# A change to a kernel

A Trainium2 kernel in raw Bass. Each change is traced through the code before it is run; then its result is given, and at the end why.

## The inputs

From the reference program:

~~~python
kernel_name = 'mk_conv_attn_hybrid_d2_conv_nchw512_r2_014330'
~~~

The reference program's inputs, by name, type and shape:

~~~text
x: float32 [8, 256, 32, 32]
L0_conv_gamma: float32 [1, 256, 1, 1]
L0_conv_w_qkv: float32 [768, 256]
L0_conv_w_out: float32 [256, 256]
L0_conv_cpb_w0: float32 [64, 2]
L0_conv_cpb_b0: float32 [64]
L0_conv_cpb_w1: float32 [64, 64]
L0_conv_cpb_b1: float32 [64]
L0_conv_cpb_w2: float32 [8, 64]
L0_conv_cpb_b2: float32 [8]
L1_attn_W: float32 [256, 768]
L1_attn_b: float32 [768]
L1_ffn_gate_weight: float32 [1, 256, 8]
L1_ffn_experts: float32 [8, 256, 256]
~~~

## The kernel

This version passes the check below. Parts that the changes do not touch are left out, as marked.

~~~python
import concourse.bass as bass
from concourse import mybir
from contextlib import ExitStack
def build(nc, x, gamma, wqkv, wout, w1q, b1cols, b1v, gatew, experts, relt, cw0, cb0, cw1, cb1, cw2, cb2,
          ident, rot, etab, out):
    F32, F16 = mybir.dt.float32, mybir.dt.float16
    ALU = mybir.AluOpType
    ACT = mybir.ActivationFunctionType
    AX = mybir.AxisListType
    B, C, N = x.shape
    P = 128
    KT = C // P
    NT = N // P
    H, D = 8, C // 8
    G = H * D // P
    HG = H // G
    W = 32
    SIDE = 2 * W - 1
    ROWS = P // W
    ZU = 2 * W - ROWS
    E = gatew.shape[1]
    M = N // E
    WS = 64.0
    QS = float(D) ** -0.5
    CH = 512
    NC = N // CH
    EPS = 1e-5
    GATE_EPS = 1e-6
    SINKHORN = 8
    RC = 7 * SIDE
    NR = SIDE * SIDE // RC
    UN = NT * G
    ST_N = UN * HG
    PRING = 9
    NB = 2
    KTU = NT
    TLAG = HG + 1
    tdram = nc.dram_tensor("bias_table", [H, SIDE * SIDE], F32).ap()
    edram = nc.dram_tensor("rel_embedding_halves", [2 * D, N], F16).ap()
    qk_dram = [nc.dram_tensor(f"query_key_halves_{i}", [B, G, (4, 6)[i], P, N], F16).ap() for i in range(2)]
    v_dram = [nc.dram_tensor(f"values_{i}", [B, P, NT, C], F32).ap() for i in range(2)]
    o_dram = nc.dram_tensor("attended_halves", [B, P, 2, KT, N], F16).ap()
    x1_dram = nc.dram_tensor("tokens_after_first", [B, P, KT, N], F32).ap()
    t_dram = nc.dram_tensor("tokens_after_attention", [B, P, KT, N], F32).ap()
    h_dram = nc.dram_tensor("normed_halves", [B, P, 2, KT, N], F16).ap()
    ctx = ExitStack()
    with ctx:
        def sb(name, shape, dt):
            return ctx.enter_context(nc.sbuf_tensor(name, shape, dt))
        def sem(name):
            return ctx.enter_context(nc.semaphore(name))
# ... lines 52 to 56 left out
        idf = sb("idf", [P, P], F32)
        ones = sb("ones", [P, P], F32)
# ... lines 59 to 62 left out
        zf = bias[:, :, :].rearrange("p h z -> p (h z)")
        PS = ctx.enter_context(nc.psum_tensor("PS", [P, 8, CH], F32))
        def reset(sems):
            nums = sorted(s.num for s in sems)
            first = [n for n in nums if n - 1 not in nums]
            for a, b in zip(first, [n for n in nums if n + 1 not in nums]):
                nc.sync.sem_clear(range(a, b + 1))
            nc.all_engine_barrier()
        with ExitStack() as es:
            def ssem(name):
                return es.enter_context(nc.semaphore(name))
            w_sum = KT * (3 * C + C + 4 * C + E)
            flat = es.enter_context(nc.sbuf_tensor("set_scratch", [P, 6 * N], F32))
            w_st = es.enter_context(nc.sbuf_tensor("set_weights", [P, w_sum + 256], F32))
# ... lines 77 to 82 left out
            WL = []
# ... lines 84 to 98 left out
            NETL = 3 * NR
            @block.sync
            def _(sp):
                for dst, src in ((rel, relt), (c_w0, cw0), (c_w1, cw1), (c_w2, cw2), (c_b0, cb0), (c_b1, cb1),
                                 (c_b2, cb2)):
                    sp.dma_start(dst, src).then_inc(net_in, 16)
                sp.dma_start(gam, gamma).then_inc(g_in, 16)
                for src, _, st in WL:
                    sp.dma_start(st, src.rearrange("(k p) n -> p k n", p=P)).then_inc(w_in, 16)
                sp.dma_start(e_f, etab).then_inc(e_in, 16)
                sp.dma_start(idf[:], ident).then_inc(cst_in, 16)
                sp.dma_start(bcol[:], b1cols).then_inc(cst_in, 16)
                sp.dma_start(bvb[:], b1v.partition_broadcast(P)).then_inc(cst_in, 16)
                sp.wait_ge(e_low, 1)
                for s in range(2):
                    sp.dma_start(edram[s * D:(s + 1) * D, :], e_p[:, s, :]).then_inc(e_out, 16)
                sp.wait_ge(net_act, NETL)
                sp.dma_start(tdram, tab).then_inc(tab_out, 16)
                sp.wait_ge(tab_out, 16)
                for p in range(P):
                    a, i = divmod(p, W)
                    first = (ROWS - 1 - a) * SIDE + W - 1 - i
                    sp.dma_start(bias[p:p + 1, :, :].rearrange("p h (u j) -> p h u j", u=ZU),
                                 bass.AP(tdram.tensor, first, [[SIDE * SIDE, H], [SIDE, ZU], [1, W]]).unsqueeze(0)
                                 ).then_inc(bias_in, 16)
                sp.wait_ge(bias_in, 16 * P)
                sp.wait_ge(e_out, 32)
                sp.wait_ge(cst_in, 48)
            @block.tensor
            def _(pe):
                pe.wait_ge(net_in, 7 * 16)
                for layer, (w_, src, rows) in enumerate(((c_w0, rel, 64), (c_w1, h0, 64), (c_w2, h1, H))):
                    for c in range(NR):
                        n = layer * NR + c
                        if n >= 4:
                            pe.wait_ge(net_act, n - 3)
                        if layer:
                            pe.wait_ge(net_dve, n - NR + 1)
                        nc.tensor.matmul(PS[0:rows, n % 4, 0:RC], w_, src[:, c * RC:(c + 1) * RC],
                                         start=True, stop=True).then_inc(net_mm, 1)
            @block.scalar
            def _(act):
                for layer, (dst, b_, rows) in enumerate(((h0, c_b0, 64), (h1, c_b1, 64), (tab, c_b2, H))):
                    for c in range(NR):
                        n = layer * NR + c
                        act.wait_ge(net_mm, n + 1)
                        nc.scalar.activation(dst[:, c * RC:(c + 1) * RC], PS[0:rows, n % 4, 0:RC], ACT.Identity,
                                             bias=b_).then_inc(net_act, 1)
                act.wait_ge(e_in, 16)
                nc.scalar.copy(e_p[:, 0, :], e_f).then_inc(e_high, 1)
                for n, (_, dst, st) in enumerate(WL):
                    act.wait_ge(w_scaled, KT * (n + 1))
                    nc.scalar.copy(dst[:, 0, :, :], st).then_inc(w_high, 1)
            @block.gpsimd
            def _(pool):
                nc.gpsimd.memset(ones[:], 1.0 / C)
                nc.gpsimd.memset(eps[:], EPS)
            @block.vector
            def _(dve):
                for layer, dst in enumerate((h0, h1)):
                    for c in range(NR):
                        n = layer * NR + c
                        dve.wait_ge(net_act, n + 1)
                        v = dst[:, c * RC:(c + 1) * RC]
                        nc.vector.scalar_tensor_tensor(out=v, in0=v, scalar=0.1, in1=v, op0=ALU.mult,
                                                       op1=ALU.max).then_inc(net_dve, 1)
                dve.wait_ge(g_in, 16)
                dve.wait_ge(w_in, 16 * len(WL))
                for n, (_, dst, st) in enumerate(WL):
                    for k in range(KT):
                        if n == 0:
                            nc.vector.tensor_scalar(st[:, k, :], st[:, k, :], gam[:, k:k + 1], WS, ALU.mult,
                                                    ALU.mult).then_inc(w_scaled, 1)
                        else:
                            nc.vector.tensor_scalar(st[:, k, :], st[:, k, :], WS, None, ALU.mult).then_inc(w_scaled, 1)
                for n, (_, dst, st) in enumerate(WL):
                    dve.wait_ge(w_high, n + 1)
                    nc.vector.tensor_tensor(dst[:, 1, :, :], st, dst[:, 0, :, :], ALU.subtract)
                dve.wait_ge(e_high, 1)
                nc.vector.tensor_tensor(e_p[:, 1, :], e_f, e_p[:, 0, :], ALU.subtract).then_inc(e_low, 1)
                dve.wait_ge(cst_in, 48)
                nc.vector.tensor_scalar(bcol[:, 0:4], bcol[:, 0:4], -QS, None, ALU.mult)
# ... lines 181 to 183 left out
        def batch(dram, b):
            return dram[bass.ds(b, 1)]
        TB_ = 4
        NCH = TB_ * NC
        TT = CH // P
        def token_phase(kind):
            with ExitStack() as es:
                def ssem(name):
                    return es.enter_context(nc.semaphore(f"{name}_{kind}"))
                def tile(name, shape, dt):
                    return es.enter_context(nc.sbuf_tensor(f"{name}_{kind}", shape, dt))
                NQ = (2 * G, 3 * G, 0)[kind]
                NV = (2, 2, 0)[kind]
                NP = (0, KT, 0)[kind]
                STG = (4, 6, 0)[kind]
                wp = (wqkv_p, w1_p, gate_p)[kind]
                XR = 4
# ... lines 201 to 216 left out
                sems = [ssem(n) for n in ("full", "res", "centred", "squared", "std", "rstd_ok",
                                          "scaled", "high", "low", "q_high", "kf_ok", "qf_ok", "qs_ok", "turned",
                                          "added", "k_high", "q_low", "vals", "gated", "rot_in")]
                (full, res, centred, squared, std, rstd_ok, scaled, high, low, q_high, kf_ok,
                 qf_ok, qs_ok, turned, added, k_high, q_low, vals, gated, rot_in) = sems
                SR = 3 if kind == 2 else 2
# ... lines 223 to 225 left out
                def x_loaded(u):
                    return loaded[u % XR], 16 * (u // XR + 1)
                def is_stored(u):
                    return stored[u % SR], 32 * (u // SR + 1)
# ... lines 230 to 249 left out
                def bank(name):
                    return PS[:, at[name] % 8, :]
# ... lines 252 to 257 left out
                        def where(u):
                            return i * TB_ + u // NC, slice((u % NC) * CH, (u % NC + 1) * CH)
# ... lines 260 to 436 left out
                        def _(pool):
                            if kind != 1:
                                return
                            pool.wait_ge(rot_in, 16)
                            for s in range(NCH * G):
                                u = s // G
                                tok = slice((u % NC) * CH, (u % NC + 1) * CH)
                                pool.wait_ge(qf_ok, s + 1)
                                if s >= 2:
                                    pool.wait_ge(added, s - 1)
                                nc.gpsimd.tensor_tensor(rf[:, s % 2, :], qf[:, s % 2, :], rots[:, 0, tok],
                                                        ALU.mult).then_inc(turned, 1)
                                pool.wait_ge(qs_ok, s + 1)
                                nc.gpsimd.tensor_tensor(qsf[:, s % 2, :], qsf[:, s % 2, :], rots[:, 1, tok],
                                                        ALU.mult).then_inc(turned, 1)
# ... lines 452 to 523 left out
        def attention_phase(layer):
            with ExitStack() as es:
                def ssem(name):
                    return es.enter_context(nc.semaphore(f"{name}_a{layer}"))
                def tile(name, shape, dt):
                    return es.enter_context(nc.sbuf_tensor(f"{name}_a{layer}", shape, dt))
                NS = (2, 3)[layer]
                stacks = tile("stacks", [P, 2, NS, HG, N], F16)
                V = tile("V", [P, NB, NT, C], F32)
# ... lines 533 to 541 left out
                    res_ = tile("res", [P, NB, 2, KT, N], F16)
                else:
                    res_ = tile("res", [P, NB, KT, N], F32)
# ... lines 545 to 547 left out
                NU = NB * UN
                NTL = NU * HG
                LK = NU * KTU
                NG = NB * G
                TG = NT * HG
                LOADS = 16 * (8 if layer == 0 else 10)
                sems = [ssem(n) for n in ("stk0", "stk1", "v_in0", "v_in1", "x_in", "full", "nmx", "exps", "t_full", "ev_act", "ev_dve",
                                          "weighed", "rs1", "rs", "spread", "rb_copy", "of", "fin", "hi", "out_st")]
# ... lines 556 to 561 left out
                def load_group(sp, q, b, g):
                    src = batch(qk_dram[layer], b)[:, g].rearrange("a s (j d) n -> d (a s) j n", d=D)
                    if layer == 0:
                        moves = [(r, 0, s) for r, s in enumerate((0, 0, 1, 1))] + [(r, 1, 2 + s) for r, s in enumerate((0, 1, 0, 1))]
                    else:
                        moves = ([(r, 0, s) for r, s in enumerate((0, 0, 2, 2))] + [(0, 1, 4), (1, 1, 5)]
                                 + [(r, 2, s) for r, s in enumerate((1, 1, 3, 3))])
                    for r, st, s in moves:
                        sp.dma_start(stacks[r * D:(r + 1) * D, q % 2, st], src[:, s]).then_inc(stk[q % 2], 16)
                def load_values(sp, slot, b):
                    sp.dma_start(V[:, slot], batch(v_dram[layer], b).rearrange("a p t c -> (a p) t c")).then_inc(v_in[slot], 16)
                with nc.Block() as block:
                    @block.sync
                    def _(sp):
                        if layer == 1:
                            for q in range(2):
                                for j in range(HG):
                                    sp.dma_start(stacks[2 * D:4 * D, q, 1, j, :], edram).then_inc(x_in, 16)
                            sp.wait_ge(x_in, 16 * 2 * HG)
                        load_group(sp, 0, 0, 0)
                        load_values(sp, 0, 0)
                        sp.wait_ge(stk0, LOADS)
                        sp.wait_ge(v_in0, 16)
                reset(sems)
                with nc.Fori(0, B // NB) as i_:
                    with nc.Block() as block:
                        @block.sync
                        def _(sp):
                            b0 = i_ * NB
                            if layer == 1:
                                for s in range(NB):
                                    sp.dma_start(res_[:, s], batch(x1_dram, b0 + s).rearrange("a p k n -> (a p) k n")).then_inc(x_in, 16)
                            load_group(sp, 1, b0, 1)
                            load_values(sp, 1, b0 + 1)
                            for q in range(2, NG + 1):
                                sp.wait_ge(full, (q - 1) * TG)
                                load_group(sp, q, (b0 + q // G) % B, q % G)
                                if q == G + 1:
                                    sp.wait_ge(weighed, UN * KTU)
                                    load_values(sp, 0, (b0 + NB) % B)
                            for s in range(NB):
                                dst = batch(o_dram if layer == 0 else t_dram, b0 + s)
                                sp.wait_ge(fin, (s + 1) * UN)
                                if layer == 0:
                                    sp.dma_start(dst.rearrange("a p s k n -> (a p) s k n"), res_[:, s]).then_inc(out_st, 16)
                                else:
                                    sp.dma_start(dst.rearrange("a p k n -> (a p) k n"), res_[:, s]).then_inc(out_st, 16)
                            for s in range(2):
                                sp.wait_ge(stk[s], LOADS * (NG // 2))
                            sp.wait_ge(v_in0, 16)
                            sp.wait_ge(v_in1, 16)
                            sp.wait_ge(out_st, 16 * NB)
                        @block.tensor
                        def _(pe):
                            def scores(i):
                                u, j, bb, g, t = place(i)
                                q = i // TG
                                if i % TG == 0 and q >= 1:
                                    pe.wait_ge(stk[q % 2], LOADS * ((q + 1) // 2))
                                if i >= 2:
                                    pe.wait_ge(*((nmx, i - 1) if layer == 0 else (exps, i - 1)))
                                parts = (0,) if layer == 0 else (0, 2)
                                for st in parts:
                                    for c in range(NC):
                                        last = nc.tensor.matmul(scores_ps[i % 2][:, c * CH:(c + 1) * CH],
                                                                stacks[:, q % 2, st, j, t * P:(t + 1) * P],
                                                                stacks[:, q % 2, 1, j, c * CH:(c + 1) * CH],
                                                                start=(st == 0), stop=(st == parts[-1]))
                                last.then_inc(full, 1)
                            def transposes(k):
                                u, kt = divmod(k, KTU)
                                if kt == 0:
                                    pe.wait_ge(exps, (u + 1) * HG)
                                if k >= 2:
                                    pe.wait_ge(tev[k % 2], k // 2)
                                for j in range(HG):
                                    last = nc.tensor.transpose(turned_ps[k % 2][:, j * P:(j + 1) * P],
                                                               ring[:, (u * HG + j) % PRING, kt * P:(kt + 1) * P], idf[:])
                                last.then_inc(t_full, 1)
                            def weigh(k):
                                u, kt = divmod(k, KTU)
                                _, _, bb, g, t = place(u * HG)
                                if k == UN * KTU:
                                    pe.wait_ge(v_in1, 16)
                                pe.wait_ge(tev[k % 2], k // 2 + 1)
                                if kt == 0 and u >= 2:
                                    pe.wait_ge(of, u - 1)
                                for j in range(HG):
                                    last = nc.tensor.matmul(out_ps[u % 2][j * D:(j + 1) * D, 0:P],
                                                            V[:, bb, kt, (g * HG + j) * D:(g * HG + j + 1) * D],
                                                            PTs[:, k % 3, j * P:(j + 1) * P],
                                                            start=(kt == 0), stop=(kt == KTU - 1), skip_group_check=True)
                                last.then_inc(weighed, 1)
                            def spread(u):
                                pe.wait_ge(rs, u + 1)
                                nc.tensor.matmul(out_ps[u % 2][:, P:2 * P], rsx[:, u % 2, :], idf[:], start=True,
                                                 stop=True).then_inc(spread_, 1)
                            scores(0)
                            for s in range(NTL + TLAG + 1):
                                for k in (2 * (s - TLAG), 2 * (s - TLAG) + 1):
                                    if 0 <= k < LK:
                                        transposes(k)
                                    if 0 <= k - 1 < LK:
                                        weigh(k - 1)
                                        if k % KTU == 0:
                                            spread(k // KTU - 1)
                                if s + 1 < NTL:
                                    scores(s + 1)
                        @block.scalar
                        def _(act):
                            def exponentials(i):
                                act.wait_ge(nmx, i + 1)
                                r = ring[:, i % PRING, :]
                                if layer == 1 and i >= PRING:
                                    act.wait_ge(t_full, KTU * ((i - PRING) // HG + 1))
                                nc.scalar.activation(r, r if layer == 0 else scores_ps[i % 2], ACT.Exp,
                                                     bias=nmax[:, i:i + 1], scale=-1.0,
                                                     accum_out=sums[:, i:i + 1]).then_inc(exps, 1)
                            def copy_out(k):
                                act.wait_ge(t_full, k + 1)
                                if k >= 3:
                                    act.wait_ge(weighed, k - 2)
                                nc.scalar.copy(PTs[:, k % 3, :], turned_ps[k % 2]).then_inc(ev_act, 1)
                            def copy_sums(u):
                                act.wait_ge(spread_, u + 1)
                                if u >= 2:
                                    act.wait_ge(of, u - 1)
                                nc.scalar.copy(rbs[:, u % 2, :], out_ps[u % 2][:, P:2 * P]).then_inc(rb_copy, 1)
                            for s in range(NTL + 2 * HG + 3):
                                if 1 <= s <= NTL:
                                    exponentials(s - 1)
                                k = 2 * (s - TLAG)
                                if 0 <= k < LK:
                                    copy_out(k)
                                v = s - 2 * HG - 2
                                if v >= 0 and v % HG == 0 and v // HG < NU:
                                    copy_sums(v // HG)
                        @block.gpsimd
                        def _(pool):
                            if layer == 1:
                                return
                            for u in range(NU):
                                _, _, bb, g, t = place(u * HG)
                                tok = slice(t * P, (t + 1) * P)
                                pool.wait_ge(of, u + 1)
                                nc.gpsimd.tensor_copy(res_[:, bb, 0, g, tok], oF[:, u % 2, :]).then_inc(hi, 1)
                                pool.wait_ge(hi, u + 1)
                                nc.gpsimd.tensor_tensor(res_[:, bb, 1, g, tok], oF[:, u % 2, :], res_[:, bb, 0, g, tok],
                                                        ALU.subtract).then_inc(fin, 1)
                        @block.vector
                        def _(dve):
                            def row_max(i):
                                u, j, bb, g, t = place(i)
                                dve.wait_ge(full, i + 1)
                                if layer == 0:
                                    if i >= PRING:
                                        dve.wait_ge(t_full, KTU * ((i - PRING) // HG + 1))
                                    z = (ZU - W - ROWS * t) * W
                                    nc.vector.tensor_tensor_reduce(
                                        out=ring[:, i % PRING, :], in0=scores_ps[i % 2], in1=bias[:, g * HG + j, z:z + N],
                                        scale=-1.0, scalar=3.0e38, op0=ALU.add, op1=ALU.min,
                                        accum_out=nmax[:, i:i + 1]).then_inc(nmx, 1)
                                else:
                                    nc.vector.tensor_reduce(nmax[:, i:i + 1], scores_ps[i % 2], AX.X,
                                                            ALU.min).then_inc(nmx, 1)
                            def copy_out(k):
                                dve.wait_ge(t_full, k + 1)
                                if k >= 3:
                                    dve.wait_ge(weighed, k - 2)
                                nc.vector.tensor_copy(PTs[:, k % 3, :], turned_ps[k % 2]).then_inc(ev_dve, 1)
                            def reciprocals(u):
                                dve.wait_ge(exps, (u + 1) * HG)
                                nc.vector.reciprocal(rsum[:, u % 2, :], sums[:, u * HG:(u + 1) * HG]).then_inc(rs1, 1)
                                dve.wait_ge(rs1, u + 1)
                                if u >= 2:
                                    dve.wait_ge(spread_, u - 1)
                                nc.vector.tensor_copy(rsx[:, u % 2, :].rearrange("p (j d) -> p j d", j=HG),
                                                      rsum[:, u % 2, :].unsqueeze(2).broadcast_to([P, HG, D])).then_inc(rs, 1)
                            def finish(u):
                                _, _, bb, g, t = place(u * HG)
                                tok = slice(t * P, (t + 1) * P)
                                dve.wait_ge(rb_copy, u + 1)
                                dve.wait_ge(weighed, (u + 1) * KTU)
                                if layer == 0 and u >= 2:
                                    dve.wait_ge(fin, u - 1)
                                nc.vector.tensor_tensor(oF[:, u % 2, :], out_ps[u % 2][:, 0:P], rbs[:, u % 2, :],
                                                        ALU.mult).then_inc(of, 1)
                                if layer == 1:
                                    dve.wait_ge(of, u + 1)
                                    dve.wait_ge(x_in, 16 * NB)
                                    nc.vector.tensor_tensor(res_[:, bb, g, tok], res_[:, bb, g, tok], oF[:, u % 2, :],
                                                            ALU.add).then_inc(fin, 1)
                            for s in range(NTL + 2 * HG + 4):
                                if s < NTL:
                                    row_max(s)
                                if s >= TLAG and (s - TLAG) % HG == 0 and (s - TLAG) // HG < NU:
                                    reciprocals((s - TLAG) // HG)
                                k = 2 * (s - TLAG) + 1
                                if 0 <= k < LK:
                                    copy_out(k)
                                v = s - 2 * HG - 3
                                if v >= 0 and v % HG == 0 and v // HG < NU:
                                    finish(v // HG)
                    reset(sems)
        token_phase(0)
        attention_phase(0)
        token_phase(1)
        attention_phase(1)
        token_phase(2)
        BE = B * E
        g4 = gates[:].rearrange("p (b t e) -> p b t e", b=B, t=NT)
        sc = sb("sink_scratch", [P, 9 * N], F32)[:, :]
        part = sc[:, 0:BE]
        rcp = sc[:, BE:2 * BE]
        gT = sc[0:BE, N:2 * N]
        gW = sc[0:BE, 2 * N:3 * N]
        top = sc[0:BE, 3 * N:3 * N + 8]
        mask = sc[:, 4 * N:4 * N + NT * BE]
        m4 = mask.rearrange("p (t b e) -> p b t e", t=NT, b=B)
        coef = sb("coef", [P, NT * BE], F32)[:, :]
        c4 = coef.rearrange("p (b t e) -> p b t e", b=B, t=NT)
        left = sc[:, 6 * N:6 * N + B * NT].rearrange("p (b t) -> p b t", b=B)
        tmp = sc[:, 7 * N:7 * N + B * NT].rearrange("p (b t) -> p b t", b=B)
        gT_src = sc[:, 8 * N:8 * N + NT * BE].rearrange("p (t c) -> p t c", t=NT)
        zf16 = zf.bitcast(F16)
        ex_p = zf16[:, 0:2 * KT * E * C].rearrange("p (s k n) -> p s k n", s=2, k=KT)
        ex_f = zf[:, KT * E * C:2 * KT * E * C].rearrange("p (k n) -> p k n", k=KT)
        with ExitStack() as es:
            def ssem(name):
                return es.enter_context(nc.semaphore(name))
            prt, tot, g_t, g_w, m_t, ch, ex_in, ex_s, ex_h, coef_done = (
                ssem(n) for n in ("prt", "tot", "g_t", "g_w", "m_t", "ch", "ex_in", "ex_s", "ex_h", "coef_done"))
            blk = ExitStack()
            block = blk.enter_context(nc.Block())
            @block.sync
            def _(sp):
                for k in range(KT):
                    sp.dma_start(ex_f[:, k, :].rearrange("p (e o) -> p e o", e=E),
                                 experts[:, k * P:(k + 1) * P, :].rearrange("e p o -> p e o")).then_inc(ex_in, 16)
            @block.scalar
            def _(act):
                for k in range(KT):
                    act.wait_ge(ex_in, 16 * KT)
                    nc.scalar.mul(ex_f[:, k, :], ex_f[:, k, :], WS).then_inc(ex_s, 1)
                for k in range(KT):
                    act.wait_ge(ex_s, k + 1)
                    nc.scalar.copy(ex_p[:, 0, k, :], ex_f[:, k, :]).then_inc(ex_h, 1)
            @block.gpsimd
            def _(pool):
                for k in range(KT):
                    pool.wait_ge(ex_h, k + 1)
                    nc.gpsimd.tensor_tensor(ex_p[:, 1, k, :], ex_f[:, k, :], ex_p[:, 0, k, :], ALU.subtract)
            @block.tensor
            def _(pe):
                for n in range(SINKHORN):
                    pe.wait_ge(prt, n + 1)
                    nc.tensor.matmul(PS[:, 2, 0:BE], ones[:], part, start=True, stop=True).then_inc(tot, 1)
                pe.wait_ge(g_t, 1)
                for t in range(NT):
                    last = nc.tensor.transpose(PS[0:BE, t // 4, (t % 4) * P:(t % 4 + 1) * P], gT_src[:, t, :], idf[:])
                last.then_inc(m_t, 1)
                pe.wait_ge(g_w, 1)
                for t in range(NT):
                    last = nc.tensor.transpose(PS[:, 3, t * BE:(t + 1) * BE], gW[:, t * P:(t + 1) * P], idf[0:BE, 0:BE])
                last.then_inc(m_t, 1)
            @block.vector
            def _(dve):
# ... lines 829 to 865 left out
        EJ = CH // C
        NJ = E // EJ
        FT = NB * NT
        HB = sb("f_halves", [P, NB, 2, KT, N], F16)
        TB = sb("f_tokens", [P, NB, KT, N], F32)
        cb = sb("f_coef", [P, NB * NT * E], F32)
        acc = sb("f_acc", [P, 2, C], F32)
# ... lines 873 to 875 left out
        NPB = 6
        def load_tokens(sp, s, b, signal):
            sp.dma_start(HB[:, s], batch(h_dram, b).rearrange("a p s k n -> (a p) s k n")).then_inc(signal, 16)
            sp.dma_start(TB[:, s], batch(t_dram, b).rearrange("a p k n -> (a p) k n")).then_inc(signal, 16)
        with nc.Block() as block:
            @block.sync
            def _(sp):
                load_tokens(sp, 0, 0, f_in0)
                sp.wait_ge(f_in0, 32)
        reset(fsem)
        with nc.Fori(0, B // NB) as i_:
            with nc.Block() as block:
                @block.sync
                def _(sp):
                    b0 = i_ * NB
                    load_tokens(sp, 1, b0 + 1, f_in1)
                    for s in range(NB):
                        sp.wait_ge(f_x, (s + 1) * NT)
                        sp.dma_start(batch(out, b0 + s).rearrange("a (k p) n -> (a p) k n", p=P), TB[:, s]).then_inc(f_out, 16)
                        if s == 0:
                            sp.wait_ge(f_out, 16)
                            load_tokens(sp, 0, (b0 + NB) % B, f_in0)
                    sp.wait_ge(f_in0, 32)
                    sp.wait_ge(f_out, 16 * NB)
                @block.tensor
                def _(pe):
                    def back(t):
                        pe.wait_ge(f_acc, (t + 1) * E)
                        if t >= 2:
                            pe.wait_ge(f_x, t - 1)
                        for k in range(KT):
                            last = nc.tensor.transpose(PS[:, NPB + t % 2, k * P:(k + 1) * P], acc[:, t % 2, k * P:(k + 1) * P], idf[:])
                        last.then_inc(f_t, 1)
                    for t in range(FT):
                        s_, tt = divmod(t, NT)
                        if t == NT:
                            pe.wait_ge(f_in1, 32)
                        for q in range(NJ):
                            n = t * NJ + q
                            if n >= NPB:
                                pe.wait_ge(f_acc, (n - NPB + 1) * EJ)
                            i = 0
                            for k in range(KT):
                                for s, w in ((0, 0), (0, 1), (1, 0)):
                                    last = nc.tensor.matmul(PS[:, n % NPB, :], HB[:, s_, s, k, tt * P:(tt + 1) * P],
                                                            ex_p[:, w, k, q * CH:(q + 1) * CH],
                                                            start=(i == 0), stop=(i == 3 * KT - 1))
                                    i += 1
                            last.then_inc(f_full, 1)
                            if q == 1 and t >= 1:
                                back(t - 1)
                    back(FT - 1)
                @block.vector
                def _(dve):
                    def add_back(t):
                        dve.wait_ge(f_t, t + 1)
                        s_, tt = divmod(t, NT)
                        if t == NT:
                            dve.wait_ge(f_in1, 32)
                        x_ = TB[:, s_, :, tt * P:(tt + 1) * P]
                        nc.vector.tensor_tensor(x_, x_, PS[:, NPB + t % 2, 0:C].rearrange("p (k n) -> p k n", k=KT),
                                                ALU.add).then_inc(f_x, 1)
                    nc.vector.tensor_scalar(cb[:], coef[:, bass.ds(i_ * (NB * NT * E), NB * NT * E)], 1.0 / WS, None,
                                            ALU.mult).then_inc(f_cf, 1)
                    dve.wait_ge(f_cf, 1)
                    for t in range(FT):
                        for e in range(E):
                            n = (t * E + e) // EJ
                            if e % EJ == 0:
                                dve.wait_ge(f_full, n + 1)
                            if e == 0 and t >= 2:
                                dve.wait_ge(f_t, t - 1)
                            ps = PS[:, n % NPB, (e % EJ) * C:(e % EJ + 1) * C]
                            c_e = cb[:, t * E + e:t * E + e + 1]
                            if e == 0:
                                ins = nc.vector.tensor_scalar(acc[:, t % 2, :], ps, c_e, None, ALU.mult)
                            else:
                                dve.wait_ge(f_acc, t * E + e)
                                ins = nc.vector.scalar_tensor_tensor(out=acc[:, t % 2, :], in0=ps, scalar=c_e,
                                                                     in1=acc[:, t % 2, :], op0=ALU.mult, op1=ALU.add)
                            ins.then_inc(f_acc, 1)
                            if e == 3 and t >= 1:
                                add_back(t - 1)
                    add_back(FT - 1)
            reset(fsem)
def kernel(**inputs):
# ... lines 962 to 966 left out
    B, C, HH, WW = a["x"].shape
    N, H = HH * WW, 8
    D = C // H
# ... lines 970 to 982 left out
    relt = con(np.stack([np.repeat(lr, len(r)), np.tile(lr, len(r))]))
# ... lines 984 to 986 left out
    rot = np.stack([np.tile(np.concatenate([s, s]), (128 // D, 1)), np.tile(np.concatenate([c, -c]), (128 // D, 1))],
# ... lines 988 to 1001 left out
    args = {k: nc.dram_tensor(f"in_{k}", list(v.shape), _mybir.dt.from_np(v.dtype), kind="ExternalInput").ap()
            for k, v in data.items()}
    out = nc.dram_tensor("out_0", [B, C, N], _mybir.dt.float32, kind="ExternalOutput").ap()
    build(nc, **args, out=out)
    res = _run(nc, [{f"in_{k}": v for k, v in data.items()}], core_ids=[0])
    return res.results[0]["out_0"].reshape(B, C, HH, WW)
~~~

## The check

Each version is built for the chip and then run in the instruction-level simulator with its race detector on. The run must end, and the outputs must be finite and agree with the reference within bounds. A version can fail by a data race, a semaphore race, a deadlock, NaN or inf, wrong values, a read of memory that it has not written, or a refusal by the build. The simulator fills memory that was never written with NaN and refuses most reads of bytes that still belong to an earlier tile.

## Change 1, to the kernel above

~~~diff
--- before.py
+++ after.py
@@ -763,10 +763,289 @@
                                 if v >= 0 and v % HG == 0 and v // HG < NU:
                                     finish(v // HG)
                     reset(sems)
+        def attention_keys_first():
+            with ExitStack() as es:
+                def ssem(name):
+                    return es.enter_context(nc.semaphore(f"{name}_kf"))
+                def tile(name, shape, dt):
+                    return es.enter_context(nc.sbuf_tensor(f"{name}_kf", shape, dt))
+                NB_ = 4
+                QHH, KHL, QL, KH1 = range(4)
+                LEAD = 2 * D
+                stacks = tile("stacks", [P, 2, 4, HG, N], F16)
+                V = tile("V", [P, 2, NT, C], F32)
+                res_ = tile("res", [P, 2, KT, N], F32)
+                half_min = tile("half_min", [P, HG * TT, NC], F32)
+                row_min = tile("row_min", [P, HG * TT], F32)
+                max_row = tile("max_row", [HG * TT, 2, P], F16)
+                PR = 4
+                o1, o2, o3, o4 = (HG * CH * n for n in (PR, PR + 2, 0, 0))
+                prob = zf[:, 0:o1].rearrange("p (r j n) -> p r j n", r=PR, j=HG)
+                acc = zf[:, o1:o2].rearrange("p (r j n) -> p r j n", r=2, j=HG)
+                rec = zf[:, o2:o2 + CH]
+                oS = zf[:, o2 + CH:o2 + 3 * CH].rearrange("p (r n) -> p r n", r=2)
+                max_ps = [PS[:, i, :] for i in range(2)]
+                score_ps = [PS[:, 2 + i, :] for i in range(3)]
+                out_ps = [PS[:, 5 + i, :] for i in range(2)]
+                den_ps = PS[:, 7, :]
+                UB = G * NC
+                NU = NB_ * UB
+                NG = NB_ * G
+                SU = KTU * HG
+                NS_ = NU * SU
+                MH = HG * TT * NC
+                MJ = MH + 1
+                PIECES = 4
+                LOADS = 16 * 9
+                ADDS = KTU - 1
+                sems = [ssem(n) for n in ("stk0", "stk1", "v_in0", "v_in1", "x_in0", "x_in1", "out_st0", "out_st1", "m_in0",
+                                          "m_in1", "emb_in", "fill", "max_full", "max_read", "min_ok", "full", "exps", "weighed",
+                                          "acc_pool", "acc_dve", "den", "recd", "scaled", "fin")]
+                (stk0, stk1, v_in0, v_in1, x_in0, x_in1, out_st0, out_st1, m_in0, m_in1, emb_in, fill, max_full, max_read, min_ok,
+                 full, exps, weighed, acc_pool, acc_dve, den, recd, scaled, fin) = sems
+                stk, v_in, x_in, out_st, m_in = (stk0, stk1), (v_in0, v_in1), (x_in0, x_in1), (out_st0, out_st1), (m_in0, m_in1)
+                def load_group(sp, q, b, g):
+                    src = batch(qk_dram[1], b)[:, g].rearrange("a s (j d) n -> d (a s) j n", d=D)
+                    for r, st, s in ((0, QHH, 0), (1, QHH, 0), (2, QHH, 2), (3, QHH, 2), (0, KHL, 4), (1, KHL, 5),
+                                     (0, QL, 1), (1, QL, 3), (0, KH1, 4)):
+                        sp.dma_start(stacks[r * D:(r + 1) * D, q % 2, st], src[:, s]).then_inc(stk[q % 2], 16)
+                def load_values(sp, n, b):
+                    sp.dma_start(V[:, n % 2], batch(v_dram[1], b).rearrange("a p t c -> (a p) t c")).then_inc(v_in[n % 2], 16)
+                def load_residual(sp, n, b):
+                    sp.dma_start(res_[:, n % 2], batch(x1_dram, b).rearrange("a p k n -> (a p) k n")).then_inc(x_in[n % 2], 16)
+                def queries(u):
+                    return (u // NC) % G, (u % NC) * CH
+                def move_maxima(sp, u, base):
+                    slot, first = queries(u)
+                    sp.wait_ge(max_read, base + MJ)
+                    for j in range(HG):
+                        sp.dma_start(stacks[LEAD:LEAD + 1, slot, QL, j, first:first + CH].rearrange("p (t n) -> p t n", n=P),
+                                     max_row[j * TT:(j + 1) * TT, u % 2, :].unsqueeze(0)).then_inc(m_in[u % 2], 16)
+                def max_product(pe, u, base, m):
+                    slot, first = queries(u)
+                    n = base + m
+                    if n >= 2:
+                        pe.wait_ge(max_read, n - 1)
+                    if m < MH:
+                        i, c = divmod(m, NC)
+                        j, t = divmod(i, TT)
+                        nc.tensor.matmul(max_ps[n % 2], stacks[:, slot, QHH, j, first + t * P:first + (t + 1) * P],
+                                         stacks[:, slot, KHL, j, c * CH:(c + 1) * CH], start=True,
+                                         stop=True).then_inc(max_full, 1)
+                    else:
+                        pe.wait_ge(min_ok, base // MJ + 1)
+                        nc.tensor.transpose(max_ps[n % 2][0:HG * TT, 0:P], row_min[:], idf[:]).then_inc(max_full, 1)
+                def max_reduce(dve, u, base, m):
+                    n = base + m
+                    if m == MH:
+                        dve.wait_ge(max_read, base + MH)
+                        nc.vector.tensor_reduce(row_min[:], half_min[:], AX.X, ALU.min).then_inc(min_ok, 1)
+                    dve.wait_ge(max_full, n + 1)
+                    if m < MH:
+                        i, c = divmod(m, NC)
+                        nc.vector.tensor_reduce(half_min[:, i, c:c + 1], max_ps[n % 2], AX.X, ALU.min).then_inc(max_read, 1)
+                    else:
+                        nc.vector.tensor_scalar(max_row[:, u % 2, :], max_ps[n % 2][0:HG * TT, 0:P], -1.0, None,
+                                                ALU.mult).then_inc(max_read, 1)
+                with nc.Block() as block:
+                    @block.sync
+                    def _(sp):
+                        sp.wait_ge(fill, 6)
+                        for q in range(2):
+                            for j in range(HG):
+                                sp.dma_start(stacks[2 * D:4 * D, q, KHL, j, :], edram).then_inc(emb_in, 16)
+                                sp.dma_start(stacks[D:2 * D, q, KH1, j, :], edram[0:D, :]).then_inc(emb_in, 16)
+                        load_group(sp, 0, 0, 0)
+                        load_values(sp, 0, 0)
+                        sp.wait_ge(emb_in, 16 * 4 * HG)
+                        sp.wait_ge(stk0, LOADS)
+                        sp.wait_ge(v_in0, 16)
+                        move_maxima(sp, 0, 0)
+                        sp.wait_ge(m_in0, 16 * HG)
+                    @block.tensor
+                    def _(pe):
+                        pe.wait_ge(emb_in, 16 * 4 * HG)
+                        pe.wait_ge(stk0, LOADS)
+                        for m in range(MJ):
+                            max_product(pe, 0, 0, m)
+                    @block.gpsimd
+                    def _(pool):
+                        for q in range(2):
+                            nc.gpsimd.memset(stacks[LEAD:P, q, QL], 0.0).then_inc(fill, 1)
+                            nc.gpsimd.memset(stacks[LEAD:P, q, KH1], 0.0).then_inc(fill, 1)
+                            pool.wait_ge(fill, 3 * q + 2)
+                            nc.gpsimd.memset(stacks[LEAD:LEAD + 1, q, KH1], 1.0).then_inc(fill, 1)
+                    @block.vector
+                    def _(dve):
+                        for m in range(MJ):
+                            max_reduce(dve, 0, 0, m)
+                reset(sems)
+                def max_jobs(s):
+                    t, fast = s % SU, SU - 5
+                    if t < fast:
+                        return range(MH * t // fast, MH * (t + 1) // fast)
+                    return (MH,) if t == fast else ()
+                DEN, REC, SCALE = 11, 13, 18
+                with nc.Fori(0, B // NB_) as i_:
+                    with nc.Block() as block:
+                        @block.sync
+                        def _(sp):
+                            b0 = i_ * NB_
+                            load_residual(sp, 0, b0)
+                            for u in range(NU):
+                                q, bb = u // NC, u // UB
+                                if u % NC == 0:
+                                    if q >= 1:
+                                        sp.wait_ge(full, u * SU)
+                                    load_group(sp, q + 1, (b0 + (q + 1) // G) % B, (q + 1) % G)
+                                if u % UB == 0:
+                                    if bb >= 1:
+                                        sp.wait_ge(weighed, u * KTU)
+                                    load_values(sp, bb + 1, (b0 + bb + 1) % B)
+                                    if bb >= 1:
+                                        sp.wait_ge(fin, bb * UB)
+                                        sp.dma_start(batch(t_dram, b0 + bb - 1).rearrange("a p k n -> (a p) k n"),
+                                                     res_[:, (bb - 1) % 2]).then_inc(out_st[(bb - 1) % 2], 16)
+                                    if bb >= 2:
+                                        sp.wait_ge(out_st[(bb - 1) % 2], 16 * ((bb + 1) // 2))
+                                    if bb + 1 < NB_:
+                                        if bb == 1:
+                                            sp.wait_ge(out_st[0], 16)
+                                        load_residual(sp, bb + 1, b0 + bb + 1)
+                                move_maxima(sp, u + 1, MJ * u)
+                            sp.wait_ge(fin, NU)
+                            sp.dma_start(batch(t_dram, b0 + NB_ - 1).rearrange("a p k n -> (a p) k n"),
+                                         res_[:, (NB_ - 1) % 2]).then_inc(out_st[(NB_ - 1) % 2], 16)
+                            for n in range(2):
+                                sp.wait_ge(out_st[n], 16 * (NB_ // 2))
+                                sp.wait_ge(stk[n], LOADS * (NG // 2))
+                                sp.wait_ge(v_in[n], 16 * (NB_ // 2))
+                                sp.wait_ge(m_in[n], 16 * HG * (NU // 2))
+                        @block.tensor
+                        def _(pe):
+                            def scores(s):
+                                u, (kt, j) = s // SU, divmod(s % SU, HG)
+                                slot, first = queries(u)
+                                if s % SU == 0 and u >= 1:
+                                    pe.wait_ge(m_in[u % 2], 16 * HG * ((u + 1) // 2))
+                                if s >= 3:
+                                    pe.wait_ge(exps, s - 2)
+                                for n, (k_, q_) in enumerate(((KHL, QHH), (KH1, QL))):
+                                    last = nc.tensor.matmul(score_ps[s % 3], stacks[:, slot, k_, j, kt * P:(kt + 1) * P],
+                                                            stacks[:, slot, q_, j, first:first + CH], start=(n == 0), stop=(n == 1))
+                                last.then_inc(full, 1)
+                            def maxima(s):
+                                u = s // SU
+                                for m in max_jobs(s):
+                                    if m == 0 and (u + 1) % NC == 0:
+                                        q = (u + 1) // NC
+                                        pe.wait_ge(stk[q % 2], LOADS * ((q + 1) // 2))
+                                    max_product(pe, u + 1, MJ * u, m)
+                            def weigh(n):
+                                u, kt = divmod(n, KTU)
+                                g, bb = (u // NC) % G, u // UB
+                                if kt == 0 and u % UB == 0 and bb >= 1:
+                                    pe.wait_ge(v_in[bb % 2], 16 * ((bb + 1) // 2))
+                                if kt == 0 and u >= 2:
+                                    pe.wait_ge(scaled, u - 1)
+                                pe.wait_ge(exps, HG * (n + 1))
+                                for j in range(HG):
+                                    last = nc.tensor.matmul(out_ps[u % 2][j * D:(j + 1) * D, :],
+                                                            V[:, bb % 2, kt, (g * HG + j) * D:(g * HG + j + 1) * D],
+                                                            prob[:, n % PR, j, :], start=(kt == 0), stop=(kt == KTU - 1),
+                                                            skip_group_check=True)
+                                last.then_inc(weighed, 1)
+                            def denominators(u):
+                                pe.wait_ge(acc_pool, ADDS * (u + 1))
+                                pe.wait_ge(acc_dve, ADDS * (u + 1))
+                                if u >= 1:
+                                    pe.wait_ge(recd, PIECES * u)
+                                for j in range(HG):
+                                    last = nc.tensor.matmul(den_ps[j * D:(j + 1) * D, :], ones[:, 0:D], acc[:, u % 2, j, :],
+                                                            start=True, stop=True, skip_group_check=True)
+                                last.then_inc(den, 1)
+                            for s in range(NS_ + SU):
+                                if s < NS_:
+                                    scores(s)
+                                    maxima(s)
+                                n, r = divmod(s - HG - 2, HG)
+                                if r == 0 and 0 <= n < NU * KTU:
+                                    weigh(n)
+                                if s >= SU and s % SU == DEN:
+                                    denominators(s // SU - 1)
+                        @block.scalar
+                        def _(act):
+                            for s in range(NS_):
+                                n, j = divmod(s, HG)
+                                if n >= PR and j in (0, HG - 1):
+                                    u, kt = divmod(n - PR, KTU)
+                                    if j == 0:
+                                        act.wait_ge(weighed, n - PR + 1)
+                                        act.wait_ge(acc_pool, ADDS * u + max(kt, 1))
+                                    else:
+                                        act.wait_ge(acc_dve, ADDS * u + max(kt, 1))
+                                act.wait_ge(full, s + 1)
+                                nc.scalar.activation(prob[:, n % PR, j, :], score_ps[s % 3], ACT.Exp,
+                                                     scale=-1.0).then_inc(exps, 1)
+                        def add_tile(eng, engine, n, heads, done):
+                            u, kt = divmod(n, KTU)
+                            if kt == 0:
+                                return
+                            engine.wait_ge(exps, HG * n + heads.stop)
+                            if kt == 1 and u >= 2:
+                                engine.wait_ge(den, u - 1)
+                            if kt >= 2:
+                                engine.wait_ge(done, ADDS * u + kt - 1)
+                            so_far = prob[:, (n - 1) % PR, heads, :] if kt == 1 else acc[:, u % 2, heads, :]
+                            eng.tensor_tensor(acc[:, u % 2, heads, :], so_far, prob[:, n % PR, heads, :],
+                                              ALU.add).then_inc(done, 1)
+                        @block.gpsimd
+                        def _(pool):
+                            def finish(u):
+                                bb, g = u // UB, (u // NC) % G
+                                _, first = queries(u)
+                                pool.wait_ge(scaled, u + 1)
+                                pool.wait_ge(x_in[bb % 2], 16 * (bb // 2 + 1))
+                                r = res_[:, bb % 2, g, first:first + CH]
+                                nc.gpsimd.tensor_tensor(r, r, oS[:, u % 2, :], ALU.add).then_inc(fin, 1)
+                            for n in range(NU * KTU):
+                                add_tile(nc.gpsimd, pool, n, slice(0, HG - 1), acc_pool)
+                                if n % KTU == 6 and n >= KTU:
+                                    finish(n // KTU - 1)
+                            finish(NU - 1)
+                        @block.vector
+                        def _(dve):
+                            def reciprocal(u, piece):
+                                dve.wait_ge(den, u + 1)
+                                if u >= 1:
+                                    dve.wait_ge(scaled, u)
+                                c = slice(piece * CH // PIECES, (piece + 1) * CH // PIECES)
+                                nc.vector.reciprocal(rec[:, c], den_ps[:, c]).then_inc(recd, 1)
+                            def scale_out(u):
+                                dve.wait_ge(recd, PIECES * (u + 1))
+                                dve.wait_ge(weighed, KTU * (u + 1))
+                                if u >= 2:
+                                    dve.wait_ge(fin, u - 1)
+                                nc.vector.scalar_tensor_tensor(out=oS[:, u % 2, :], in0=out_ps[u % 2], scalar=1.0 / C,
+                                                               in1=rec[:, :], op0=ALU.mult, op1=ALU.mult).then_inc(scaled, 1)
+                            for s in range(NS_ + SU):
+                                if s < NS_:
+                                    for m in max_jobs(s):
+                                        max_reduce(dve, s // SU + 1, MJ * (s // SU), m)
+                                n, r = divmod(s - HG - 1, HG)
+                                if r == 0 and 0 <= n < NU * KTU:
+                                    add_tile(nc.vector, dve, n, slice(HG - 1, HG), acc_dve)
+                                if s >= SU:
+                                    u, t = s // SU - 1, s % SU
+                                    if REC <= t < REC + PIECES:
+                                        reciprocal(u, t - REC)
+                                    if t == SCALE:
+                                        scale_out(u)
+                    reset(sems)
         token_phase(0)
         attention_phase(0)
         token_phase(1)
-        attention_phase(1)
+        attention_keys_first()
         token_phase(2)
         BE = B * E
         g4 = gates[:].rearrange("p (b t e) -> p b t e", b=B, t=NT)
~~~

### Trace

**1. The diff, hunk by hunk.**
- New function `attention_keys_first`: SBUF tiles `stacks`, `V`, `res_`, `half_min`, `row_min`, `max_row`; `prob`, `acc`, `rec`, `oS` inside `zf`; banks 0-1 `max_ps`, 2-4 `score_ps`, 5-6 `out_ps`, 7 `den_ps`; 24 semaphores; a setup block, then a loop over four batches per trip.
- The call: `attention_phase(1)` becomes `attention_keys_first()`.

**2. Numbers.** `stacks[r * D:...]` with r to 3 fills 128 partitions, so D=32, C=256, G=2, HG=4, KT=2. N=1024 (W=32), NT=KTU=8, NC=2, TT=4. Hence UB=4, NU=16, NG=8, SU=32, NS_=512, MH=32, MJ=33, ADDS=7, LOADS=144.

**3. Space.** Does `zf` hold the views? `bias` has 8·60·32 = 15360 words. `prob` ends at 8192, `acc` at 12288, `rec` at 12800, `oS` at 13824. It fits. Layer 1 never reads `bias`, and layer 0 needed all of it, so nothing made by setup can live there. Whether token_phase(1) leaves anything there for token_phase(2) lies in lines left out. The tiles are 65536+16384+16384 plus under 1 KiB, about 99 KB. Layer 0 needs stacks 32768, V 16384, res 32768 and a nine-slot ring of 36864, which is more.

**4. The arithmetic.** The old product was (q_hi,q_hi,r_hi,r_hi)·(k_hi,k_lo,e_hi,e_lo) plus the low query halves. The new one is `KHL`ᵀ`QHH` plus `KH1`ᵀ`QL`: q_lo·k_hi, r_lo·e_hi, and partition 64, a one times `max_row` = -min. The score becomes s - min(s), and `scale=-1.0` gives exp(min - s). Rounding `max_row` to fp16 shifts every key of a query alike and cancels in the division. `ones` holds 1/C, so `den` is sum/C, `rec` is C/sum, and `scalar=1.0 / C` restores the quotient. Values agree; only low-by-low terms are dropped.

**5. Setup block.** Who writes rows 64-127 of `QL` and `KH1`? GpSimd memsets, with `pool.wait_ge(fill, 3 * q + 2)` at 2 and 5 before the ones row. SP waits for 6. KH1 rows 0-31 come from the load, 32-63 from `edram[0:D, :]`; KHL rows 64-127 from `edram`. emb_in is 16 DMAs = 256 = 16·4·4. All 128 rows of each operand are written before the first matmul.

**6. Maxima pipeline.** Products n use banks n%2 and wait `max_read` n-1. For m=32 DVE waits `max_read` base+32, reduces [128,16,2] to `row_min`, and PE waits `min_ok`, then transposes to [16,128]. `max_jobs`: t=0 gives m=0; t=26 ends at 32; t=27 gives 32. DVE meets the jobs in the same steps as PE, so no cycle arises. `row_min` is rewritten only after the earlier transpose was seen through `max_full`. `max_row[:, (u+1) % 2]` was last read by the DMA for u-1, whose `m_in` PE waited for before scores of u-1; a later `max_full` carries that to DVE.

**7. The maxima DMA.** Source: `max_row[j * TT:(j + 1) * TT, u % 2, :].unsqueeze(0)`, shape [1,4,128], whose four partitions now sit in dim 1. Is this addressed rightly? The Trainium skill's DMA page warns that an SBUF-side pattern whose non-leading dim steps whole partitions builds and mis-addresses, since the partition comes from dim 0. Read that way, row 1 would begin 256 fp16 elements later in one partition, past the end of its 2·128 row. Here dim 0 has size 1, though, and the printed lines do not show whether the builder drops it, leaving [4,128] with partitions leading. The skill's engine-count rule does speak of the slowest non-size-1 dim, but that concerns k, not addressing. This stays open and is the main risk. The destination, one partition at 64, [1,4,128], stays in its row.

**8. Counts of m_in and stk.** u=1 waits m_in1≥64, u=2 m_in0≥64, u=15 m_in1≥512. Moves for u+1=1..16 give eight per semaphore, 512 each, matching the end waits. A same-semaphore move two units later follows PE's wait for the former through `max_read`. Loads q=1..8 give 4·144 each; PE at u+1=2 waits stk1≥144, at 16 stk0≥576. `load_group(q+1)` waits full≥u·32, so slot (q-1)%2 has no score reader left; its max products ran earlier still on PE. u=16 lands on slot 0, column 0, of batch b0+4, as the next trip needs.

**9. V and residual.** V slot 0 is reloaded at u=4 after weighed≥32, slot 1 at u=8 after 64, slot 0 at u=12. bb=3 waits v_in1≥32. Residual 2 waits out_st0≥16; residual 3 waits out_st1≥16 after its own store; the u=12 store waits out_st0≥32. The ends are 32 each. GpSimd's `x_in` waits are 16,16,32,32.

**10. Deadlock at u=4.** SP waits fin≥4 before `move_maxima(sp, 5, ...)`. finish(3) runs after GpSimd's tile 38, needing exps 155 and scaled≥4 (DVE step 146). PE reaches step 159 without m_in for u=5, and group 3 was issued before the wait. SP therefore resumes; it is a stall only.

**11. prob ring and accumulators.** ACT tile n at j=0 waits weighed≥n-3 and acc_pool≥7u+max(kt,1) for tile n-4; at j=3 likewise acc_dve. kt=0 tiles are consumed by the kt=1 add, hence the max. For n=4: weigh(0) is at PE step 6, and DVE add of tile 1 at step 9 needs exps 8. ACT's index 19 needs acc_dve≥1, available. `acc` slot reuse waits den≥u-1. In-place adds wait on their own previous count.

**12. Output banks and tails.** weigh kt=0 waits scaled≥u-1 for banks 5-6. The denominator waits recd≥4u for bank 7; each reciprocal waits scaled≥u before rewriting `rec`. The heads write separate quadrants, so the start flags clear only their own bits. Last trip: weigh(127) is at step 514, denominators(15) at 523, reciprocals at 525-528, scale at 530, all below 544. `oS` reuse waits fin≥u-1. Score banks wait exps≥s-2 for three slots.

**13. Operands.** GpSimd touches only SBUF. DVE takes one PSUM input at most. fp16 and fp32 matmul pairs match, with 512 columns in one bank. ACT Exp gives no bias; its default is the builder's.

**14. Weighing.** Counts, ring orders and the arithmetic close. The riskiest new access is the four-partition source under `unsqueeze(0)`. Its order closes with `sp.wait_ge(max_read, base + MJ)`; its addressing depends on the size-1 dim being harmless. The forecast is a pass, with an out-of-bounds or refused source pattern as the main alternative.

Verdict before the run: it passes the check (chance of passing: 75 in 100).

### Result

The version was refused by the build.

~~~text
ValueError: I-8725: neuron-cc cannot compile the DMA traced at kernel.py:822. Its source access pattern on max_row_kf is [[1, 1], [256, 4], [1, 128]] ([step, count] in elements, after Bass reshaped it to match the other side), starting at element 0. Dim 0 has a step of 1, but dim 0 on SB visits partitions, which are 256 elements apart in this tensor. To stay inside one partition, make that partition dim 0 with a count of 1 and put the steps in later dims, for example tile[p : p + 1, :].rearrange("o (a b) -> o a b", b=...). To visit several partitions, step a multiple of 256 elements, or issue one DMA for each step of dim 0.
  line 1285, in kernel: res = _run(nc, [{f"in_{k}": v for k, v in data.items()}], core_ids=[0])
~~~

## Trying a fix

Step 7 left this open: the source of `max_row_kf` under `.unsqueeze(0)`. The message settles it: [1, 1] leads, [256, 4] follows, so four partitions sit outside dim 0. One DMA per row keeps dim 0 on one partition; `m_in` waits then need `16 * HG * TT`. No other printed DMA source does this.

~~~diff
--- before.py
+++ after.py
@@ -819,7 +819,8 @@
                     slot, first = queries(u)
                     sp.wait_ge(max_read, base + MJ)
-                    for j in range(HG):
-                        sp.dma_start(stacks[LEAD:LEAD + 1, slot, QL, j, first:first + CH].rearrange("p (t n) -> p t n", n=P),
-                                     max_row[j * TT:(j + 1) * TT, u % 2, :].unsqueeze(0)).then_inc(m_in[u % 2], 16)
+                    for r in range(HG * TT):
+                        j, t = divmod(r, TT)
+                        sp.dma_start(stacks[LEAD:LEAD + 1, slot, QL, j, first + t * P:first + (t + 1) * P],
+                                     max_row[r:r + 1, u % 2, :]).then_inc(m_in[u % 2], 16)
                 def max_product(pe, u, base, m):
                     slot, first = queries(u)
@@ -862,5 +863,5 @@
                         sp.wait_ge(v_in0, 16)
                         move_maxima(sp, 0, 0)
-                        sp.wait_ge(m_in0, 16 * HG)
+                        sp.wait_ge(m_in0, 16 * HG * TT)
                     @block.tensor
                     def _(pe):
@@ -921,5 +922,5 @@
                                 sp.wait_ge(stk[n], LOADS * (NG // 2))
                                 sp.wait_ge(v_in[n], 16 * (NB_ // 2))
-                                sp.wait_ge(m_in[n], 16 * HG * (NU // 2))
+                                sp.wait_ge(m_in[n], 16 * HG * TT * (NU // 2))
                         @block.tensor
                         def _(pe):
@@ -928,5 +929,5 @@
                                 slot, first = queries(u)
                                 if s % SU == 0 and u >= 1:
-                                    pe.wait_ge(m_in[u % 2], 16 * HG * ((u + 1) // 2))
+                                    pe.wait_ge(m_in[u % 2], 16 * HG * TT * ((u + 1) // 2))
                                 if s >= 3:
                                     pe.wait_ge(exps, s - 2)
~~~

Both sides become [1, 128] inside one partition, so the refused pattern is gone. Each unit now adds 256 to its `m_in`, and all three waits follow; eight units give 2048 per semaphore, which `bias_in` already reaches. No space is added. The order through `max_read` is unchanged. The remaining risk is a later fault that the refusal hid, in the build or in the first simulated run, so a pass is likely but not certain. Chance of passing: 80 in 100.

The patched version passed the check.

The run confirms that the build takes one DMA per row and that the counts of `16 * HG * TT` balance; the patched version was not run on a chip. The patch cures the fault for the check and adds no ordering. It gives up the grouped move: a unit now takes 16 DMAs instead of four. The three changed waits were not tested one by one.

## Why change 1 failed

An SBUF access pattern names its partitions through dim 0 alone; the DMA page of the Trainium skill gives this rule, with later dims as steps inside that partition's row, and the build enforces it here. Before the change no such move was needed: `attention_phase(1)` kept each row's minimum in its own partition of `nmax` and used it as the `bias` of the Exp.

On a chip. The build refuses this version, so no program exists and nothing reaches a chip.

The trace in hindsight. Step 7 reached the right line, gave the shape [1,4,128] and named the rule that decides, then left the question open: "the printed lines do not show whether the builder drops it". Step 14 made the forecast of a pass depend on the size-1 dim being harmless, which the refusal shows it was not. The code showed that `unsqueeze(0)` makes dim 0 a single entry and the partition step a later dim. The engine-count wording about a "non-size-1 dim" does not concern addressing, as step 7 itself said. The other printed DMA source with `unsqueeze(0)`, `bass.AP(tdram.tensor, ...)`, is a DRAM pattern and lends no support to an SBUF source of several partitions. The alternative in step 14, a "refused source pattern", named the right line.

The patched version passed, so no second fault stood behind the refusal for the check.

Step 3 has one wrong number: layer 0's `res_`, `[P, NB, 2, KT, N]` in fp16, takes 2·2·2·1024·2 = 16384 bytes per partition, not 32768. The four tiles it lists then sum to 102400 bytes, still above the new function's 99 KB, so its conclusion stands.

Step 4 is loose where it says that the score becomes s - min(s): `half_min` holds minima of the `QHH` by `KHL` product alone, without the `QL` terms. The value subtracted is still one constant per query, so it cancels in the division and the step's conclusion stands.

To carry over. When a DMA reads or writes several SBUF partitions, write out the [step, count] list of its SBUF side: a leading `unsqueeze(0)` moves the partition step out of dim 0, and that pattern is refused even though the added dim has size 1.
